# A change to a kernel

A Trainium2 kernel in raw Bass. Each change is traced through the code before it is run; then its result is given, and at the end why.

## The inputs

The reference program's inputs, by name, type and shape:

~~~text
x: float32 [4, 512, 512]
ctx_2048: float32 [4, 64, 512]
mask_BxS2_ik0: int32 [4, 64]
g_xattn: float32 [1]
g_ffn: float32 [1]
L0_xattn_Wq: float32 [512, 512]
L0_xattn_bq: float32 [512]
L0_xattn_Wk: float32 [512, 512]
L0_xattn_bk: float32 [512]
L0_xattn_Wv: float32 [512, 512]
L0_xattn_bv: float32 [512]
L0_xattn_Wo: float32 [512, 512]
L0_xattn_bo: float32 [512]
L0_xattn_ln_gamma: float32 [512]
L0_xattn_ln_beta: float32 [512]
L0_xattn_residual_scale: float32 []
L0_ffn_gate_weight: float32 [8, 512]
L0_ffn_gate_up_proj: float32 [8, 2048, 512]
L0_ffn_down_proj: float32 [8, 512, 1024]
~~~

## The kernel

This version passes the check below. Parts that the changes do not touch are left out, as marked.

~~~python
import concourse.bass as bass
from concourse import mybir
from contextlib import ExitStack
ALU = mybir.AluOpType
ACT = mybir.ActivationFunctionType
AX = mybir.AxisListType
F32 = mybir.dt.float32
F32R = mybir.dt.float32r
I32 = mybir.dt.int32
F16 = mybir.dt.float16
P = 128
H = 512
KC = H // P
NB = 4
S = 512
TT = S // P
NT = NB * TT
TOK = NB * S
T = 64
# ... lines 20 to 22 left out
E = 8
I = 1024
# ... lines 25 to 31 left out
SLOTT = MAXT + 3
# ... lines 33 to 38 left out
RING = 4
def flamingo_gated_block(nc, x, ctx_t, consts, w_attn, b_rows, w_exp, out):
    st = ExitStack()
    with st:
        def sb(name, shape, dt=F32, scope=st):
            return scope.enter_context(nc.sbuf_tensor(name, shape, dt))
        def sem(name):
            return st.enter_context(nc.semaphore(name))
        bank = [st.enter_context(nc.psum_tensor(f"bank{i}", [P, 512], F32)) for i in range(8)]
# ... lines 48 to 53 left out
        ident = sb("ident", [P, P])
        logits = sb("logits", [P, NT, E])
# ... lines 56 to 59 left out
        gate_w = cst[:, NB + 2 * KC + 3:NB + 2 * KC + 3 + KC * E].rearrange("p (k e) -> p k e", k=KC)
# ... lines 61 to 85 left out
        dh = sb("dh", [P, TT, H], F32, pa)
        xr = sb("xr", [P, TT, H], F32, pa)
# ... lines 88 to 101 left out
        ht = sb("ht", [P, 2, KC, P], F32, pa)
# ... lines 103 to 136 left out
        rsh = sb("rsh", [P, TT], F32, pa)
# ... lines 138 to 192 left out
        wload = [sem(f"attn_weights{w}_loaded") for w in range(4)]
        cload, xload, rload, crload, setup = (sem(n) for n in
            ("constants_loaded", "x_loaded", "residual_loaded", "context_loaded", "pool_setup"))
        gates_ready, w_hi_done, w_lo_done = sem("gates_ready"), sem("attn_w_hi"), sem("attn_w_lo")
        dset, row_load = sem("vector_setup"), sem("bias_rows_loaded")
        wk_load = [sem(f"key_weight_chunk{k}_loaded") for k in range(1, KC)]
        wk_h, wk_l = sem("key_weight_hi"), sem("key_weight_lo")
        wv_load = [sem(f"value_weight_chunk{k}_loaded") for k in range(1, KC)]
        wv_h, wv_l = sem("value_weight_hi"), sem("value_weight_lo")
        ln_bias, ln_stats, ln_mean, ln_var, ln_rstd, hs_done = (sem(n) for n in
            ("ln_bias", "ln_stats", "ln_mean", "ln_var", "ln_rstd", "hs_done"))
        xt_tr, xt_h, xt_l = sem("xt_transposed"), sem("xt_hi_done"), sem("xt_lo_done")
        c_h, c_l, kv_mm, kv_sb, k_h, k_l, v_h, v_l = (sem(n) for n in
            ("context_hi", "context_lo", "kv_product", "kv_biased", "k_hi_placed", "k_lo_placed",
             "v_hi_placed", "v_lo_placed"))
        q_mm, q_h, q_l = sem("q_product"), sem("q_hi_done"), sem("q_lo_done")
        s_mm, s_clip, s_exp, e_h, e_l = (sem(n) for n in
            ("scores_product", "scores_clipped", "exp_done", "exp_hi_done", "exp_lo_done"))
        pair_mm, o_ev, den_c, den_r, r_h, r_l, r_mm, o_nd, o_h, o_l = (sem(n) for n in
            ("pair_product", "context_copied", "sums_copied", "sums_inverted", "inverse_hi", "inverse_lo",
             "inverse_spread", "context_normalised", "o_hi_done", "o_lo_done"))
        o_l2, last_xb = sem("o_lo_second_half_done"), sem("last_x_with_beta")
        d_mm, dstats, dmean, dvar, drstd, dgam, xb_done, x1_done = (sem(n) for n in
            ("delta_product", "delta_stats", "delta_mean", "delta_var", "delta_rstd",
             "delta_gamma", "x_with_beta", "x1_done"))
        hstats, hmean, hvar, hrstd, hbias, h_done = (sem(n) for n in
            ("h_stats", "h_mean", "h_var", "h_rstd", "h_bias", "h_done"))
        bo_done = sem("delta_bias_split")
        h_tr, h_ev, lg_mm, lg_done = (sem(n) for n in ("h_transposed", "h_evacuated", "logits_product", "logits_done"))
# ... lines 222 to 227 stand in the diff
        w_next, w_moved = sem("slot_weights_taken"), sem("slot_weights_moved")
        tables = sem("tables_ready")
        raw_in = [sem(f"raw_piece{p}_loaded") for p in range(GU + DH)]
        gu_hi, gu_split, dn_h, dn_split = (sem(n) for n in ("gu_hi_done", "gu_split_done", "down_hi_done", "down_split_done"))
        idx_g, idx_s, gath, scat = (sem(n) for n in ("gather_index", "scatter_index", "rows_gathered", "rows_scattered"))
        gt_tr, gt_h, gt_l = sem("slot_rows_transposed"), sem("slot_rows_hi"), sem("slot_rows_lo")
        gu_mm, silu_done, hid_done, hd_tr, hd_h, hd_l = (sem(n) for n in
            ("gate_up_product", "silu_done", "hidden_done", "hidden_transposed", "hidden_hi", "hidden_lo"))
        y_mm, y_ready, y_free = sem("down_product"), sem("y_ready"), sem("y_added")
        block = st.enter_context(nc.Block())
        def product3(eng, psum, a_hi, a_lo, b_hi, b_lo, n=KC, first=True, last=True):
            for k in range(n):
                for j, (a, b) in enumerate(((a_hi, b_hi), (a_hi, b_lo), (a_lo, b_hi))):
                    mm = eng.matmul(psum, a(k), b(k), start=(first and k == 0 and j == 0),
                                    stop=(last and k == n - 1 and j == 2))
            return mm
        k_bank = (bank[0], bank[1], bank[6], bank[7])
        LAST = NB - 1
        tail_bank = (bank[4], bank[5], bank[6], bank[7])
        weight_halves = ((wk_hi[:, :, :], wk_lo[:, :, :]), (wv_hi[:, :, :], wv_lo[:, :, :]),
                         (wq_hi[:, :, :], wq_lo[:, :, :]), (wo_hi[:, :, :], wo_lo[:, :, :]))
        def h_bank(t, tail):
            return bank[t if tail else t % 2]
        def v_heads(n, q, g):
            v = v_all[g * T:g * T + T, bass.ds(n + 1 - g, 1), :].rearrange("p o (m a d) -> p (o m) a d", m=KC, a=4)
# ... lines 253 to 256 left out
        def _(sp):
            sp.dma_start(c_raw[:, :, :], ctx_t).then_inc(crload, 16)
            for k in range(KC):
                sp.dma_start(raw[:, 0, k * H:(k + 1) * H], w_attn[0][:, k * H:(k + 1) * H]).then_inc(
                    wk_load[k - 1] if k else wload[0], 16)
            for k in range(KC):
                sp.dma_start(raw[:, 1, k * H:(k + 1) * H], w_attn[1][:, k * H:(k + 1) * H]).then_inc(
                    wv_load[k - 1] if k else wload[1], 16)
            sp.dma_start(xs[:, :, :], x_b[0]).then_inc(xload, 16)
            sp.dma_start(raw[:, 2, :], w_attn[2]).then_inc(wload[2], 16)
            sp.dma_start(rows[:, :, :], b_rows.partition_broadcast(P)).then_inc(row_load, 16)
            sp.dma_start(raw[:, 3, :], w_attn[3]).then_inc(wload[3], 16)
            for t in range(TT):
                sp.sem_inc(x1_store[t], 16)
                sp.sem_inc(h_store[t], 16)
            def stores(n):
                for t in range(TT):
                    sp.wait_ge(x1_done, n * TT + t + 1)
                    sp.dma_start(out_rows[n * TT + t], xr[:, t, :]).then_inc(x1_store[t], 16)
                    sp.wait_ge(h_done, n * TT + t + 1)
                    sp.dma_start(h_rows[n * TT + t], dh[:, t, :]).then_inc(h_store[t], 16)
            def batch(b, back):
                sp.wait_ge(hs_done, b * TT + TT)
                sp.dma_start(xs[:, :, :], x_b[b + 1]).then_inc(xload, 16)
                if back:
# ... lines 282 to 288 stand in the diff
            with sp.Fori(1, LAST) as b:
                batch(b, True)
            stores(LAST - 1)
            sp.wait_ge(o_l, NT)
            sp.wait_ge(o_l2, KC)
            sp.wait_ge(e_l, NB * PAIRS)
            for p in range(2):
                sp.dma_start(raw[:, p, :], w_exp[0, p]).then_inc(raw_in[p], 16)
            sp.wait_ge(d_mm, NT)
            for p in range(2, GU):
                sp.dma_start(raw[:, p, :], w_exp[0, p]).then_inc(raw_in[p], 16)
            stores(LAST)
            for t in range(TT):
                sp.wait_ge(x1_store[t], 16 * (NB + 1))
                sp.wait_ge(h_store[t], 16 * (NB + 1))
            sp.wait_ge(lg_done, TT + NT)
            for p in range(GU, GU + DH):
                sp.dma_start(raw[:, p, :], w_exp[0, p]).then_inc(raw_in[p], 16)
            sp.wait_ge(cw_ready, 1)
            sp.dma_start(h_cw, cw[:, :, :]).then_inc(cw_store, 16)
            sp.wait_ge(gath, 16)
            with sp.Fori(1, E) as e:
                for p in range(GU):
                    sp.wait_ge(gu_split, (e - 1) * GU + p + 1)
                    sp.dma_start(raw[:, p, :], w_exp[e, p]).then_inc(raw_in[p], 16)
                for p in range(DH):
                    sp.wait_ge(dn_split, (e - 1) * DH + p + 1)
                    sp.dma_start(raw[:, GU + p, :], w_exp[e, GU + p]).then_inc(raw_in[GU + p], 16)
        @block.vector
        def _(dve):
            dve.sem_inc(hd_l, 2)
            dve.sem_inc(lg_done, TT)
            dve.wait_ge(crload, 16)
            dve.wait_ge(c_h, 1)
            dve.tensor_tensor(c_lo[:, :, :], c_raw[:, :, :], f32(c_hi[:, :, :]), ALU.subtract).then_inc(c_l, 1)
            def split_weight(w):
                hi, lo = (a.rearrange("p k n -> p (k n)") for a in weight_halves[w])
                dve.wait_ge(w_hi_done, w - 1)
                if w == 3:
                    dve.scalar_tensor_tensor(out=lo, in0=raw[:, w, :], scalar=tg[:, 2:3], in1=f32(hi),
                                             op0=ALU.mult, op1=ALU.subtract).then_inc(w_lo_done, 1)
                else:
                    dve.tensor_tensor(lo, raw[:, w, :], f32(hi), ALU.subtract).then_inc(w_lo_done, 1)
            def ln_statistics(n, tiles=range(TT)):
# ... lines 333 to 345 left out
                dve.tensor_scalar(mn_a[:, :], mv_a[:, :, 0], -1.0, None, ALU.mult)
                dve.tensor_scalar(ve_a[:, :], mv_a[:, :, 1], EPS, None, ALU.add).then_inc(ln_var, 1)
            def x_low(n, k, first=False):
                dve.wait_ge(xt_h, n * KC + k + 1)
                dve.tensor_tensor(xt_lo[:, k, :], (k_bank[k] if first else bank[k % 2])[:, :], f32(xt_hi[:, k, :]),
                                  ALU.subtract).then_inc(xt_l, 1)
            def q_low(n, m):
                dve.wait_ge(q_h, n * KC + m + 1)
                dve.scalar_tensor_tensor(out=q_lo[:, m, :], in0=bank[2 + m % 2][:, :], scalar=bcol[:, 0, m:m + 1],
                                         in1=f32(q_hi[:, m, :]), op0=ALU.add, op1=ALU.subtract).then_inc(q_l, 1)
            def k_low(n):
                for g in range(4):
# ... lines 358 to 360 left out
                    dve.tensor_tensor(kbd_lo[r, :, c], k_all[r, :, bass.ds(n * T, T)], f32(kbd_hi[r, :, c]),
                                      ALU.subtract).then_inc(k_l, 1)
            def v_low(n):
                for i in range(4):
# ... lines 365 to 367 left out
                    dve.tensor_tensor(vbd_lo[r, :, q, 2 * q + g, :], v_heads(n, q, g),
                                      f32(vbd_hi[r, :, q, 2 * q + g, :]), ALU.subtract).then_inc(v_l, 1)
            def invert_sums(n):
# ... lines 371 to 374 left out
                dve.tensor_scalar(r_two[0:LO_ROW + NH, :], rden[:, :], 1.0, None, ALU.mult).then_inc(r_h, 1)
                dve.wait_ge(r_h, n + 1)
                dve.tensor_tensor(r_two[2 * LO_ROW:3 * LO_ROW + NH, :], rden[:, :], f32(r_two[0:LO_ROW + NH, :]),
                                  ALU.subtract).then_inc(r_l, 1)
            def normalise(n, m):
                dve.wait_ge(r_mm, n * KC + m + 1)
                dve.wait_ge(o_ev, n * KC + m + 1)
                dve.tensor_tensor(o_un[:, m, :], bank[m % 2][:, :], o_un[:, m, :], ALU.mult).then_inc(o_nd, 1)
            def update_and_residual(n, u, r, last=False):
                delta = None if u is None else tail_bank[u] if last else bank[2 + u % 2]
                if r is not None:
                    dve.wait_ge(dgam, n * TT + r + 1)
                    dve.wait_ge(drstd, n * TT + r + 1)
# ... lines 388 to 393 stand in the diff
                                             in1=(xs if last else xr)[:, r, :],
                                             op0=ALU.mult, op1=ALU.add).then_inc(x1_done, 1)
                    dve.wait_ge(x1_done, n * TT + r + 1)
                    dve.bn_stats(st6h[:, r, :], xr[:, r, :]).then_inc(hstats, 1)
                if u is not None:
                    dve.wait_ge(d_mm, n * TT + u + 1)
# ... lines 400 to 405 left out
                    dve.wait_ge(hmean, n * TT + r + 1)
                    dve.tensor_scalar(veh[:, r:r + 1], mvh[:, r, 1:2], EPS, None, ALU.add).then_inc(hvar, 1)
                if u is not None:
                    plain(dve)
                    dve.wait_ge(dstats, n * TT + u + 1)
                    dve.bn_aggr(mv[:, u, :], st6[:, u, :]).then_inc(dmean, 1)
# ... lines 412 to 425 stand in the diff
                    dve.wait_ge(s_exp, b * PAIRS + s - 1)
                dve.tensor_scalar(sc[:, s % 2, :], bank[4 + s % 2][:, :], lim[:, bass.ds(b, 1)], -CLIP,
                                  ALU.min, ALU.max).then_inc(s_clip, 1)
            def scale_rows():
                dve.wait_ge(gates_ready, 1)
                dve.tensor_scalar(rows[:, 1, :], rows[:, 1, :], tg[:, 2:3], None, ALU.mult).then_inc(dset, 1)
                dve.tensor_scalar(rows[:, 2:4, :], rows[:, 2:4, :], tg[:, 0:1], None, ALU.mult).then_inc(dset, 1)
            def split_bias():
                dve.wait_ge(dset, 5)
                dve.wait_ge(setup, 22)
                dve.tensor_scalar(bo_two[0:1, :], rows[0:1, 1, :], 1.0, None, ALU.mult).then_inc(bo_done, 1)
                dve.tensor_scalar(bo_two[LO_ROW:LO_ROW + 1, :], rows[LO_ROW:LO_ROW + 1, 1, :], 1.0, None,
                                  ALU.mult).then_inc(bo_done, 1)
                dve.wait_ge(bo_done, 2)
                dve.tensor_tensor(bo_two[LO_ROW:LO_ROW + 1, :], rows[LO_ROW:LO_ROW + 1, 1, :],
                                  f32(bo_two[LO_ROW:LO_ROW + 1, :]), ALU.subtract).then_inc(bo_done, 1)
# ... lines 442 to 447 left out
            def batch(b, back):
                if back:
# ... lines 450 to 477 left out
                if back:
# ... lines 479 to 482 left out
                if not back:
# ... lines 484 to 493 left out
            for k in range(KC):
                dve.wait_ge(wk_h, k + 1)
                dve.tensor_tensor(wk_lo[:, k, :], raw[:, 0, k * H:(k + 1) * H], f32(wk_hi[:, k, :]),
                                  ALU.subtract).then_inc(wk_l, 1)
            for k in range(KC):
                dve.wait_ge(wv_h, k + 1)
                dve.tensor_tensor(wv_lo[:, k, :], raw[:, 1, k * H:(k + 1) * H], f32(wv_hi[:, k, :]),
                                  ALU.subtract).then_inc(wv_l, 1)
            ln_statistics(0)
            dve.wait_ge(kv_mm, 1)
            dve.wait_ge(cload, 16)
            for m in range(KC):
                kb = dve.tensor_scalar(k_all[:, m, :], k_bank[m][:, 0:NB * T], bcol[:, 1, m:m + 1], None, ALU.add)
                if m % 2 == 1:
                    kb.then_inc(kv_sb, 1)
            dve.tensor_scalar(tg[:, 2:3], gsc[:, 2:3], 0.0, 0.3, ALU.max, ALU.min).then_inc(dset, 1)
            dve.tensor_scalar(lim[:, :], mask_sb[:, :], 0.5, 2.0 * CLIP, ALU.is_gt, ALU.mult).then_inc(dset, 1)
            split_weight(2)
# ... lines 512 to 517 stand in the diff
            k_low(0)
            q_low(0, 0)
            dve.wait_ge(dset, 2)
            dve.tensor_scalar(lim[:, :], lim[:, :], -CLIP, None, ALU.add).then_inc(dset, 1)
            dve.wait_ge(dset, 3)
            q_low(0, 1)
            clip(0, 0, True)
# ... lines 525 to 527 left out
            def normalise_half(half, m):
# ... lines 529 to 532 left out
                dve.tensor_tensor(o_un[:, m, cols], tail_bank[m][:, cols], o_un[:, m, cols], ALU.mult).then_inc(o_nd, 1)
            def first_half_low(m):
                dve.wait_ge(o_h, LAST * KC + m + 1)
                dve.tensor_tensor(o_lo[:, m, 0:S // 2], o_un[:, m, 0:S // 2], f32(o_hi[:, m, 0:S // 2]),
                                  ALU.subtract).then_inc(o_l, 1)
# ... lines 538 to 557 left out
            for t in range(TT + 1):
                update_and_residual(LAST, t if t < TT else None, t - 1 if t > 0 else None, last=True)
            for t in range(TT):
                keep_logits(NB - 1, t)
            def split_lo(dst, hi, p, done):
                dve.tensor_tensor(dst.rearrange("p k n -> p (k n)"), raw[:, p, :],
                                  f32(hi.rearrange("p k n -> p (k n)")), ALU.subtract).then_inc(done, 1)
# ... lines 565 to 572 left out
            def bc(ap):
                return ap.to_broadcast(NE3)
            dve.wait_ge(rt_pool, 12)
            dve.wait_ge(lg_done, TT + NT)
            def bc(ap):
                return ap.to_broadcast(NE3)
# ... lines 579 to 633 left out
            link(dve.tensor_tensor(ind[:, :, :], iota_tile[:, :].unsqueeze(1).to_broadcast([P, E, SLOTT]),
                                   tend[:, :, :].to_broadcast([P, E, SLOTT]), ALU.is_ge))
            link(dve.tensor_reduce(tabf[:, :, 0], ind[:, 0:E - 1, :].rearrange("p e n -> p n e"), AX.X, ALU.add))
            link(dve.memset(tabf[:, :, 1:4], 0.0))
            link(dve.tensor_tensor(tabf[:, 0:SLOTT - 1, 1], tabf[:, 1:SLOTT, 0], tabf[:, 0:SLOTT - 1, 0], ALU.subtract))
# ... lines 639 to 645 left out
            dve.tensor_tensor(gt_lo[:, :, :].rearrange("p k n -> p (k n)"), bank[6][:, :],
                              f32(gt_hi[:, :, :].rearrange("p k n -> p (k n)")), ALU.subtract).then_inc(gt_l, 1)
# ... lines 648 to 651 left out
            with dve.Fori(0, used) as g:
                expert = dve.value_load(tile_tab[0:1, bass.ds(g, 1), 0:1].rearrange("p a b -> p (a b)"), min_val=0, max_val=E - 1)
                last = dve.value_load(tile_tab[0:1, bass.ds(g, 1), 1:2].rearrange("p a b -> p (a b)"), min_val=0, max_val=1)
                first = dve.value_load(tile_tab[0:1, bass.ds(g, 1), 2:3].rearrange("p a b -> p (a b)"), min_val=0, max_val=1)
                def hidden_lo(p):
                    dve.wait_ge(hd_h, g * GU + p + 1)
                    dve.tensor_tensor(hd_lo[:, 2 * p:2 * p + 2, :].rearrange("p k n -> p (k n)"),
                                      bank[4 + p % 2][:, 0:256],
                                      f32(hd_hi[:, 2 * p:2 * p + 2, :].rearrange("p k n -> p (k n)")),
                                      ALU.subtract).then_inc(hd_l, 1)
# ... lines 662 to 669 left out
                for p in range(GU):
                    dve.wait_ge(silu_done, g * GU + p + 1)
                    dve.tensor_tensor(hid[:, p, :], silu[:, p, :], bank[p][:, 256:512], ALU.mult).then_inc(hid_done, 1)
                    if p >= 2:
                        hidden_lo(p - 2)
                    if p < 2:
                        with dve.If(last):
# ... lines 677 to 683 left out
                dve.tensor_tensor(gt_lo[:, :, :].rearrange("p k n -> p (k n)"), bank[6][:, :],
                                  f32(gt_hi[:, :, :].rearrange("p k n -> p (k n)")), ALU.subtract).then_inc(gt_l, 1)
                with dve.If(last):
                    next_lo(2)
                    next_lo(3)
        @block.gpsimd
        def _(pool):
            pool.memset(ident[:, :], 0.0).then_inc(setup, 1)
            pool.wait_ge(setup, 1)
# ... lines 693 to 698 stand in the diff
            pool.memset(den[:, :], 1.0).then_inc(setup, 1)
            pool.wait_ge(setup, 14)
            for g in range(2):
                pool.memset(f32(hsel[g * T:g * T + T, NH - 2 + g:NH - 1 + g]), 1.0).then_inc(setup, 1)
            for i, row in enumerate((0, LO_ROW, 2 * LO_ROW, 3 * LO_ROW)):
                pool.wait_ge(setup, 16 + i)
# ... lines 705 to 711 left out
            def ln_inverse(n):
# ... lines 713 to 715 left out
                pool.tensor_tensor(nm_a[:, :], mn_a[:, :], rs_a[:, :], ALU.mult).then_inc(ln_bias, 1)
            def o_low(n, m):
                pool.wait_ge(o_h, n * KC + m + 1)
                pool.tensor_tensor(o_lo[:, m, :], o_un[:, m, :], f32(o_hi[:, m, :]), ALU.subtract).then_inc(o_l, 1)
            def add_beta(n, t):
                pool.wait_ge(rload, (n + 1) * 16)
                pool.tensor_tensor(xr[:, t, :], xr[:, t, :], rows[:, 3, :], ALU.add).then_inc(xb_done, 1)
# ... lines 723 to 725 left out
            def inverse_h(n, t):
                pool.wait_ge(hvar, n * TT + t + 1)
                pool.tensor_tensor(rsh[:, t:t + 1], veh[:, t:t + 1], mhalf[:, 0:1], ALU.pow).then_inc(hrstd, 1)
                plain(pool)
                pool.wait_ge(hrstd, n * TT + t + 1)
                pool.tensor_scalar(nmh[:, t:t + 1], mvh[:, t, 0:1], rsh[:, t:t + 1], -1.0,
                                   ALU.mult, ALU.mult).then_inc(hbias, 1)
            def ex_low(b, s):
                pool.wait_ge(e_h, b * PAIRS + s + 1)
                pool.tensor_tensor(ex_lo[:, s % RING, :], ex[:, s % 2, :], f32(ex_hi[:, s % RING, :]),
                                   ALU.subtract).then_inc(e_l, 1)
            def batch(b, back):
                if back:
# ... lines 739 to 811 left out
            for m in range(KC):
                pool.wait_ge(o_h, NT + m + 1)
                pool.tensor_tensor(o_lo[:, m, S // 2:S], o_un[:, m, S // 2:S], f32(o_hi[:, m, S // 2:S]),
                                   ALU.subtract).then_inc(o_l2, 1)
            inverse_delta(LAST - 1, 2)
            inverse_h(LAST - 1, 1)
            last_x_beta(0)
            inverse_delta(LAST - 1, 3)
            inverse_h(LAST - 1, 2)
            last_x_beta(1)
            inverse_h(LAST - 1, 3)
            for t in range(TT + 1):
                if t < TT:
                    inverse_delta(LAST, t)
                if t >= 1:
                    inverse_h(LAST, t - 1)
                if t < 2:
                    last_x_beta(t + 2)
            pool.wait_ge(rt, weight_step[0])
            pool.tensor_tensor(w_oh[:, :, :, :], oh[:, :, :, :], wk[:, :, :].unsqueeze(3).to_broadcast(NE4),
                               ALU.mult).then_inc(rt_pool, 1)
            pool.wait_ge(rt_pool, 13)
            pool.tensor_tensor(cw[:, :, :], w_oh[:, 0, :, :], w_oh[:, 1, :, :], ALU.add).then_inc(cw_ready, 1)
            pool.wait_ge(rt, tile_step[0])
            for t in range(NT):
                pool.tensor_scalar(tok_tile[:, 1, t, :], iota_tile[:, :], tile_f[:, 1, t:t + 1], tok1[:, t:t + 1],
                                   ALU.is_equal, ALU.mult).then_inc(entry_tok, 1)
            pool.wait_ge(slots, 1)
            for t in range(TT):
                pool.wait_ge(h_store[t], 16 * (NB + 1))
            pool.wait_ge(cw_store, 16)
            pool.wait_ge(pad_store, 80)
            def gather(rows):
                pool.indirect_dma_start(out=xg[:, 0:HW], out_offset=None, in_=h_dram[:, :],
                                        in_offset=bass.IndirectOffsetOnAxis(ap=rows, axis=0)
# ... lines 847 to 857 left out
            with pool.Fori(0, used) as g:
# ... lines 859 to 862 left out
                pool.tensor_copy(g_idx[:, :], slot_idx[:, bass.ds(g + 2, 1)]).then_inc(idx_g, 1)
# ... lines 864 to 867 left out
                pool.tensor_copy(s_idx[:, :], slot_idx[:, bass.ds(g, 1)]).then_inc(idx_s, 1)
# ... lines 869 to 871 left out
                pool.indirect_dma_start(out=out[:, :],
                                        out_offset=bass.IndirectOffsetOnAxis(ap=s_idx[:, 0:1], axis=0),
# ... lines 874 to 878 left out
            for t in range(TT):
                pool.wait_ge(x1_store[t], 16 * (NB + 1))
        @block.scalar
        def _(act):
            act.sem_inc(y_free, 1)
            act.wait_ge(crload, 16)
            act.activation(c_hi[:, :, :], c_raw[:, :, :], ACT.Copy).then_inc(c_h, 1)
            def split_weight(w):
                act.wait_ge(wload[w], 16)
                hi = weight_halves[w][0].rearrange("p k n -> p (k n)")
                if w == 3:
                    act.wait_ge(dset, 1)
                    act.activation(hi, raw[:, w, :], ACT.Copy, scale=tg[:, 2:3]).then_inc(w_hi_done, 1)
                else:
                    act.activation(hi, raw[:, w, :], ACT.Copy).then_inc(w_hi_done, 1)
            def normalise_x(n, tiles=range(TT)):
                act.wait_ge(ln_bias, n + 1)
                for t in tiles:
                    act.activation(hs[:, t, :], xs[:, t, :], ACT.Identity, scale=rs_a[:, t:t + 1],
                                   bias=nm_a[:, t:t + 1]).then_inc(hs_done, 1)
            def x_high(n, chunks=range(KC), first=False):
                for k in chunks:
                    act.wait_ge(xt_tr, n * KC + k + 1)
                    act.activation(xt_hi[:, k, :], (k_bank[k] if first else bank[k % 2])[:, :], ACT.Copy).then_inc(xt_h, 1)
# ... lines 903 to 906 left out
            def k_high(n):
                for g in range(4):
                    r = slice(g * HD, g * HD + HD)
                    act.activation(kbd_hi[r, :, (g % 2) * T:(g % 2) * T + T], k_all[r, :, bass.ds(n * T, T)],
                                   ACT.Copy).then_inc(k_h, 1)
            def v_high(n):
                for i in range(4):
                    q, g = i // 2, i % 2
                    act.activation(vbd_hi[g * T:g * T + T, :, q, 2 * q + g, :], v_heads(n, q, g),
                                   ACT.Copy).then_inc(v_h, 1)
            def o_high(n, m):
                act.wait_ge(o_nd, n * KC + m + 1)
                act.activation(o_hi[:, m, :], o_un[:, m, :], ACT.Copy).then_inc(o_h, 1)
            def normalise_h(n, t):
                act.wait_ge(x1_done, n * TT + t + 1)
                act.wait_ge(hbias, n * TT + t + 1)
                act.activation(dh[:, t, :], xr[:, t, :], ACT.Identity, scale=rsh[:, t:t + 1],
                               bias=nmh[:, t:t + 1]).then_inc(h_done, 1)
            def h_copy(n, t, tail=False):
                act.wait_ge(h_tr, n * TT + t + 1)
                if tail and t >= 2:
                    act.wait_ge(lg_mm, n * TT + t - 1)
                act.activation(ht[:, t % 2, :, :].rearrange("p k n -> p (k n)"), h_bank(t, tail)[:, :],
# ... lines 930 to 937 stand in the diff
                    act.wait_ge(e_l, b * PAIRS + s - 1)
                act.activation(ex[:, s % 2, :], sc[:, s % 2, :], ACT.Exp, scale=INV_SCALE).then_inc(s_exp, 1)
                act.wait_ge(s_exp, b * PAIRS + s + 1)
                if not first:
                    act.wait_ge(pair_mm, b * PAIRS + s - RING + 1)
                act.activation(ex_hi[:, s % RING, :], ex[:, s % 2, :], ACT.Copy).then_inc(e_h, 1)
            def o_copy(b, m, back):
                act.wait_ge(pair_mm, b * PAIRS + 2 * m + 2)
                if back:
                    act.wait_ge(o_l, (b - 1) * KC + m + 1)
                act.activation(o_un[:, m, :], bank[6][:, :], ACT.Copy).then_inc(o_ev, 1)
            def copy_sums(b):
                act.wait_ge(pair_mm, b * PAIRS + PAIRS)
                for half in range(2):
                    dn = act.activation(den[half * LO_ROW:half * LO_ROW + NH, :],
                                        bank[7][0:NH, half * (S // 2):(half + 1) * (S // 2)], ACT.Copy, scale=1.0 + 1e-8)
                dn.then_inc(den_c, 1)
            def batch(b, back):
                def exps(s):
                    act.wait_ge(s_clip, b * PAIRS + s + 1)
                    act.wait_ge(e_l, b * PAIRS + s - 1)
                    act.activation(ex[:, s % 2, :], sc[:, s % 2, :], ACT.Exp, scale=INV_SCALE).then_inc(s_exp, 1)
# ... lines 960 to 962 left out
                    act.activation(ex_hi[:, s % RING, :], ex[:, s % 2, :], ACT.Copy).then_inc(e_h, 1)
                if back:
                    for m in range(KC):
                        o_high(b - 1, m)
                    o_copy(b, 0, back)
                    exps(4)
                    exps(5)
                    o_copy(b, 1, back)
# ... lines 971 to 974 left out
                    normalise_h(b - 1, 0)
                    o_copy(b, 2, back)
                    x_high(b + 1, range(2, KC))
                    normalise_h(b - 1, 1)
                else:
# ... lines 980 to 982 left out
                    o_copy(b, 0, back)
# ... lines 984 to 986 left out
                    o_copy(b, 1, back)
# ... lines 988 to 990 left out
                    o_copy(b, 2, back)
# ... lines 992 to 994 left out
                if back:
                    h_copy(b - 1, 0)
                    normalise_h(b - 1, 2)
# ... lines 998 to 1005 left out
                if back:
                    normalise_h(b - 1, 3)
# ... lines 1008 to 1011 left out
                if back:
                    h_copy(b - 1, 2)
                    keep_logits(b - 1, 1)
                q_high(b + 1, 2)
                if back:
                    h_copy(b - 1, 3)
                exp_and_high(b + 1, 2)
                if back:
                    keep_logits(b - 1, 2)
                exp_and_high(b + 1, 3)
                q_high(b + 1, 3)
                if back:
                    keep_logits(b - 1, 3)
            for k in range(KC):
                act.wait_ge(wk_load[k - 1] if k else wload[0], 16)
                act.activation(wk_hi[:, k, :], raw[:, 0, k * H:(k + 1) * H], ACT.Copy).then_inc(wk_h, 1)
            act.dma_start(cst[:, :], consts).then_inc(cload, 16)
            for k in range(KC):
                act.wait_ge(wv_load[k - 1] if k else wload[1], 16)
                act.activation(wv_hi[:, k, :], raw[:, 1, k * H:(k + 1) * H], ACT.Copy).then_inc(wv_h, 1)
            split_weight(2)
            act.wait_ge(cload, 16)
# ... lines 1034 to 1049 left out
            def o_high_half(half):
                cols = slice(half * (S // 2), (half + 1) * (S // 2))
                act.wait_ge(d_mm, (LAST - 1 + half) * TT + 2 * (1 - half))
                for m in range(KC):
                    act.wait_ge(o_nd, (LAST + half) * KC + m + 1)
                    act.activation(o_hi[:, m, cols], o_un[:, m, cols], ACT.Copy).then_inc(o_h, 1)
# ... lines 1056 to 1062 left out
            exp_and_high(LAST, 7)
            o_copy(LAST, 2, True)
            copy_sums(LAST)
            o_copy(LAST, 3, True)
            normalise_h(LAST - 1, 0)
            h_copy(LAST - 1, 0)
# ... lines 1069 to 1093 stand in the diff
            first_gu(2)
            act.wait_ge(rt, diff_step[0])
            act.activation(wk[:, 1, :], wk[:, 1, :], ACT.Exp).then_inc(rt_act, 1)
            first_gu(3)
            act.wait_ge(tables, 1)
            act.wait_ge(gt_tr, 1)
            act.activation(gt_hi[:, :, :].rearrange("p k n -> p (k n)"), bank[6][:, :], ACT.Copy).then_inc(gt_h, 1)
            act.activation(w_nxt[:, :], xg[:, H:H + 1], ACT.Copy).then_inc(w_next, 1)
            act.wait_ge(w_next, 1)
            act.activation(w_cur[:, :], w_nxt[:, :], ACT.Copy).then_inc(w_moved, 1)
            used = act.value_load(n_tiles[0:1, 0:1], min_val=1, max_val=MAXT)
            act.preload_act_table(ACT.Silu)
            with act.Fori(0, used) as g:
                expert = act.value_load(tile_tab[0:1, bass.ds(g, 1), 0:1].rearrange("p a b -> p (a b)"), min_val=0, max_val=E - 1)
                last = act.value_load(tile_tab[0:1, bass.ds(g, 1), 1:2].rearrange("p a b -> p (a b)"), min_val=0, max_val=1)
                first = act.value_load(tile_tab[0:1, bass.ds(g, 1), 2:3].rearrange("p a b -> p (a b)"), min_val=0, max_val=1)
                def hidden_hi(p):
                    act.wait_ge(hd_tr, g * GU + p + 1)
                    act.activation(hd_hi[:, 2 * p:2 * p + 2, :].rearrange("p k n -> p (k n)"),
                                   bank[4 + p % 2][:, 0:256], ACT.Copy).then_inc(hd_h, 1)
# ... lines 1114 to 1121 left out
                for p in range(GU):
# ... lines 1123 to 1126 left out
                    if p < 3:
                        with act.If(last):
# ... lines 1129 to 1135 left out
                act.activation(gt_hi[:, :, :].rearrange("p k n -> p (k n)"), bank[6][:, :], ACT.Copy).then_inc(gt_h, 1)
                act.wait_ge(w_moved, g + 1)
                act.activation(w_nxt[:, :], xg[:, bass.ds(expert + last + H, 1)], ACT.Copy).then_inc(w_next, 1)
                with act.If(last):
# ... lines 1140 to 1143 left out
                act.activation(y_sb[:, :], bank[7][:, :], ACT.Copy, scale=w_cur[:, 0:1]).then_inc(y_ready, 1)
                act.wait_ge(y_ready, g + 2)
                act.wait_ge(w_next, g + 2)
                act.activation(w_cur[:, :], w_nxt[:, :], ACT.Copy).then_inc(w_moved, 1)
        @block.tensor
        def _(pe):
            pe.sem_inc(y_ready, 1)
            pe.wait_ge(setup, 2)
            def stay_busy(n, psum):
                for _ in range(n):
                    pe.transpose(psum[:, 0:P], ident[:, :], ident[:, :])
            def x_transposes(n, chunks=range(KC)):
                pe.wait_ge(hs_done, n * TT + TT)
                for k in chunks:
                    if k >= 2:
                        pe.wait_ge(xt_l, n * KC + k - 1)
                    for t in range(TT):
                        tr = pe.transpose(bank[k % 2][:, t * P:(t + 1) * P], hs[:, t, k * P:(k + 1) * P], ident[:, :])
                    tr.then_inc(xt_tr, 1)
            def first_x_transposes():
                for t in range(TT):
                    pe.wait_ge(hs_done, t + 1)
                    for k in range(KC):
                        tr = pe.transpose(k_bank[k][:, t * P:(t + 1) * P], hs[:, t, k * P:(k + 1) * P], ident[:, :])
                        if t == TT - 1:
                            tr.then_inc(xt_tr, 1)
            def q_product(n, m):
                for k in range(KC):
                    if m == 0:
                        pe.wait_ge(xt_l, n * KC + k + 1)
                    mm = product3(pe, bank[2 + m % 2][:, :], lambda _: wq_hi[:, k, m * P:(m + 1) * P],
                                  lambda _: wq_lo[:, k, m * P:(m + 1) * P], lambda _: xt_hi[:, k, :],
                                  lambda _: xt_lo[:, k, :], n=1, first=(k == 0), last=(k == KC - 1))
                mm.then_inc(q_mm, 1)
            def scores(b, m):
# ... lines 1179 to 1183 left out
                for j, (k_, q_) in enumerate(((kbd_hi, q_hi), (kbd_hi, q_lo), (kbd_lo, q_hi))):
                    for half in range(2):
                        r = slice(half * 64, half * 64 + 64)
                        mm = pe.matmul(bank[4 + half][:, :], k_[r, m, :], q_[r, m, :], start=(j == 0), stop=(j == 2))
                        if j == 2:
                            mm.then_inc(s_mm, 1)
            def pv(b, s, back):
# ... lines 1191 to 1194 left out
                if j == 0 and (m >= 1 or back):
                    pe.wait_ge(o_ev, b * KC + m)
                if s == 0 and back:
                    pe.wait_ge(den_c, b)
                product3(pe, bank[6][:, :],
                         lambda k: vbd_hi[:, m, j, :, :].rearrange("p a d -> p (a d)"),
                         lambda k: vbd_lo[:, m, j, :, :].rearrange("p a d -> p (a d)"),
                         lambda k: ex_hi[:, s % RING, :], lambda k: ex_lo[:, s % RING, :], n=1, first=(j == 0), last=(j == 1))
                at = NH - 2 - 2 * s
                for a, e_ in enumerate((ex_hi, ex_lo)):
                    mm = pe.matmul(bank[7][:, :], hsel[:, at:at + P], e_[:, s % RING, :],
                                   start=(s == 0 and a == 0), stop=(s == PAIRS - 1 and a == 1))
                mm.then_inc(pair_mm, 1)
            def spread(n, m):
                if m == 0:
                    pe.wait_ge(r_l, n + 1)
                    pe.wait_ge(lg_done, n * TT + TT)
                if m >= 2:
                    pe.wait_ge(o_nd, n * KC + m - 1)
                for half in range(2):
                    cols = slice(half * (S // 2), (half + 1) * (S // 2))
                    mm = pe.matmul(bank[m % 2][:, cols], bsel[:, half, m, :, :].rearrange("p a d -> p (a d)"), r_two[:, :],
                                   start=True, stop=True)
                mm.then_inc(r_mm, 1)
            def o_product(n, t):
                if t >= 2:
                    pe.wait_ge(dgam, n * TT + t - 1)
                for k in range(KC):
                    if t == 0:
                        pe.wait_ge(o_l, n * KC + k + 1)
                    mm = product3(pe, bank[2 + t % 2][:, :],
                                  lambda _: o_hi[:, k, t * P:(t + 1) * P], lambda _: o_lo[:, k, t * P:(t + 1) * P],
                                  lambda _: wo_hi[:, k, :], lambda _: wo_lo[:, k, :],
                                  n=1, first=(k == 0), last=False)
                pe.matmul(bank[2 + t % 2][:, :], two_rows[:, :], bo_two[:, :], start=False, stop=True).then_inc(d_mm, 1)
            def last_spread():
                pe.wait_ge(r_l, NB)
                pe.wait_ge(s_clip, NB * PAIRS)
                pe.wait_ge(o_ev, NT)
                for m in range(KC):
                    for half in range(2):
                        cols = slice(half * (S // 2), (half + 1) * (S // 2))
                        mm = pe.matmul(tail_bank[m][:, cols], bsel[:, half, m, :, :].rearrange("p a d -> p (a d)"), r_two[:, :],
                                       start=True, stop=True)
                    mm.then_inc(r_mm, 1)
            def last_o_product(t):
                pe.wait_ge(o_nd, NT + t + 1)
                if t == 2:
                    pe.wait_ge(o_l2, KC)
                for k in range(KC):
                    if t == 0:
                        pe.wait_ge(o_l, LAST * KC + k + 1)
                    mm = product3(pe, tail_bank[t][:, :],
                                  lambda _: o_hi[:, k, t * P:(t + 1) * P], lambda _: o_lo[:, k, t * P:(t + 1) * P],
                                  lambda _: wo_hi[:, k, :], lambda _: wo_lo[:, k, :],
# ... lines 1250 to 1260 stand in the diff
                for k in range(KC):
                    mm = pe.matmul(h_bank(t, tail)[:, 0:E], ht[:, t % 2, k, :], gate_w[:, k, :],
                                   start=(k == 0), stop=(k == KC - 1))
                mm.then_inc(lg_mm, 1)
            def v_product(n, psum, first=False):
                two = slice(n * T, n * T + 2 * T)
                for k in range(KC):
                    if first:
                        pe.wait_ge(wv_l, k + 1)
                    mm = product3(pe, psum[:, :], lambda _: c_hi[:, k, two], lambda _: c_lo[:, k, two],
                                  lambda _: wv_hi[:, k, :], lambda _: wv_lo[:, k, :], n=1, first=(k == 0), last=(k == KC - 1))
                mm.then_inc(kv_mm, 1)
            def first_half(b):
# ... lines 1274 to 1280 left out
                pe.wait_ge(kv_sb, 2 + NB + 1)
# ... lines 1282 to 1285 left out
            def batch(b, back):
                if back:
# ... lines 1288 to 1308 left out
                    h_transposes(b - 1, 0)
                else:
                    first_half(b)
                pv(b, 6, back)
                if back:
                    pe.wait_ge(dgam, b * TT - 1)
                q_product(b + 1, 0)
                if back:
                    pe.wait_ge(xt_l, b * KC + KC + 4)
                    h_transposes(b - 1, 1)
                    router(b - 1, 0)
                pv(b, 7, back)
                if back:
# ... lines 1322 to 1324 left out
                if back:
                    h_transposes(b - 1, 2)
                    router(b - 1, 1)
# ... lines 1328 to 1330 left out
                if back:
                    h_transposes(b - 1, 3)
                    router(b - 1, 2)
                pe.wait_ge(q_l, b * KC + KC + 2)
                q_product(b + 1, 3)
                if back:
                    router(b - 1, 3)
            stay_busy(30, bank[3])
            pe.wait_ge(c_l, 1)
            for k in range(KC):
                pe.wait_ge(wk_l, k + 1)
                for m in range(KC):
                    mm = product3(pe, k_bank[m][:, 0:NB * T], lambda _: wk_hi[:, k, m * P:(m + 1) * P],
                                  lambda _: wk_lo[:, k, m * P:(m + 1) * P], lambda _: c_hi[:, k, 0:NB * T],
                                  lambda _: c_lo[:, k, 0:NB * T], n=1, first=(k == 0), last=(k == KC - 1))
            mm.then_inc(kv_mm, 1)
            pe.wait_ge(setup, 22)
            v_product(3, bank[5], True)
# ... lines 1349 to 1354 stand in the diff
            pe.wait_ge(kv_sb, 5)
            q_product(0, 1)
            pe.wait_ge(kv_sb, 6)
            scores(0, 0)
            pe.wait_ge(q_l, 1)
            q_product(0, 2)
# ... lines 1361 to 1380 left out
            o_product(LAST - 1, 1)
            pv(LAST, 6, True)
            pv(LAST, 7, True)
            o_product(LAST - 1, 2)
            h_transposes(LAST - 1, 0)
            last_spread()
# ... lines 1387 to 1403 stand in the diff
                router(NB - 1, t, tail=True)
            stay_busy(22, bank[7])
            pe.wait_ge(rt_pool, 12)
            pe.wait_ge(rt, sel_step[0])
            selv = sel[:, :, :].rearrange("p t e -> p (t e)")
            width = (NT + 1) * E
            pe.matmul(bank[0][:, 0:width], upper[:, :], selv, start=True, stop=False, skip_group_check=True)
            for s in range(1, NT + 1):
                mm = pe.matmul(bank[0][:, s * E:width], ones[:, :], selv[:, 0:width - s * E],
                               start=False, stop=(s == NT), skip_group_check=True)
            mm.then_inc(rt_pe, 1)
            stay_busy(16, bank[7])
            for c in range(TOPK):
                for t in range(NT):
# ... lines 1418 to 1420 left out
                    mm = pe.matmul(bank[2][:, 0:SLOTT], oh_place[:, c, t, :], tok_tile[:, c, t, :],
                                   start=(c == 0 and t == 0), stop=(c == TOPK - 1 and t == NT - 1))
            mm.then_inc(rt_pe, 1)
            stay_busy(22, bank[7])
            pe.wait_ge(tables, 1)
            def slot_rows(n):
                pe.wait_ge(gath, n * 16 + 16)
                for k in range(KC):
                    tr = pe.transpose(bank[6][:, k * P:(k + 1) * P], xg[:, k * P:(k + 1) * P], ident[:, :])
                tr.then_inc(gt_tr, 1)
            slot_rows(0)
            stay_busy(6, bank[7])
            used = pe.value_load(n_tiles[0:1, 0:1], min_val=1, max_val=MAXT)
            with pe.Fori(0, used) as g:
                expert = pe.value_load(tile_tab[0:1, bass.ds(g, 1), 0:1].rearrange("p a b -> p (a b)"), min_val=0, max_val=E - 1)
                def hidden_t(p):
                    pe.wait_ge(hid_done, g * GU + p + 1)
                    pe.wait_ge(hd_l, g * GU + p + 1)
                    for c in range(2):
                        tr = pe.transpose(bank[4 + p % 2][:, c * P:(c + 1) * P], hid[:, p, c * P:(c + 1) * P], ident[:, :])
                    tr.then_inc(hd_tr, 1)
                def down(c):
# ... lines 1443 to 1448 left out
                    mm = product3(pe, bank[7][:, :], lambda k: hd_hi[:, c, :], lambda k: hd_lo[:, c, :],
                                  lambda k: dn_hi[:, c // 4, c % 4, :], lambda k: dn_lo[:, c // 4, c % 4, :],
                                  n=1, first=(c == 0), last=(c == IC - 1))
                    if c == IC - 1:
                        mm.then_inc(y_mm, 1)
# ... lines 1454 to 1502 left out
~~~

## The check

Each version is built for the chip and then run in the instruction-level simulator with its race detector on. The run must end, and the outputs must be finite and agree with the reference within bounds. A version can fail by a data race, a semaphore race, a deadlock, NaN or inf, wrong values, a read of memory that it has not written, or a refusal by the build. The simulator fills memory that was never written with NaN and refuses most reads of bytes that still belong to an earlier tile.

## Change 1, to the kernel above

~~~diff
--- before.py
+++ after.py
@@ -222,6 +222,7 @@
         x1_store = [sem(f"x1_tile{t}_stored") for t in range(TT)]
         h_store = [sem(f"h_tile{t}_stored") for t in range(TT)]
         pad_store = sem("pad_rows_stored")
+        gate_ones, gate_mm, gate_centred = (sem(n) for n in ("gate_mean_selector", "gate_mean_product", "gate_centred"))
         entry, entry_tok = sem("slot_entries_placed"), sem("slot_entries_token")
         rt, rt_pool, rt_act, rt_pe = (sem(n) for n in ("routing_vector", "routing_pool", "routing_act", "routing_product"))
         slots, cw_ready, cw_store = sem("slots_ready"), sem("combine_weights_ready"), sem("combine_weights_stored")
@@ -282,7 +283,9 @@
                     stores(b - 1)
                 for t in range(TT):
                     sp.wait_ge(x1_store[t], (b + 1) * 16)
-                if not back:
+                if back:
+                    sp.wait_ge(h_tr, b * TT)
+                else:
                     sp.wait_ge(kv_mm, 1 + NB)
                 sp.dma_start(xr[:, :, :], x_b[b]).then_inc(rload, 16)
             batch(0, False)
@@ -388,6 +391,7 @@
                     if last:
                         dve.wait_ge(last_xb, r + 1)
                         dve.wait_ge(x1_store[r], 16 * NB)
+                        dve.wait_ge(h_tr, (n - 1) * TT + r + 1)
                     else:
                         dve.wait_ge(xb_done, n * TT + r + 1)
                     dve.scalar_tensor_tensor(out=xr[:, r, :], in0=dh[:, r, :], scalar=rs[:, r:r + 1],
@@ -412,14 +416,13 @@
                     dve.wait_ge(dmean, n * TT + u + 1)
                     dve.tensor_scalar(ve[:, u:u + 1], mv[:, u, 1:2], EPS, None, ALU.add).then_inc(dvar, 1)
                     dve.wait_ge(h_store[u], (n + 1) * 16)
-                    if last:
-                        dve.wait_ge(h_tr, (n - 1) * TT + u + 1)
                     dve.scalar_tensor_tensor(out=dh[:, u, :], in0=delta[:, :], scalar=mv[:, u, 0:1],
                                              in1=rows[:, 2, :], op0=ALU.subtract, op1=ALU.mult).then_inc(dgam, 1)
             def keep_logits(n, t):
                 dve.wait_ge(lg_mm, n * TT + t + 1)
-                dve.tensor_copy(logits[:, bass.ds(n * TT + t, 1), :].rearrange("p a e -> p (a e)"),
-                                h_bank(t, True)[:, 0:E]).then_inc(lg_done, 1)
+                dve.wait_ge(hrstd, n * TT + t + 1)
+                dve.tensor_scalar(logits[:, bass.ds(n * TT + t, 1), :].rearrange("p a e -> p (a e)"),
+                                  h_bank(t, True)[:, 0:E], rsh[:, t:t + 1], None, ALU.mult).then_inc(lg_done, 1)
             def clip(b, s, first=False):
                 dve.wait_ge(s_mm, b * PAIRS + s + 1)
                 if not first:
@@ -512,6 +515,9 @@
             dve.wait_ge(row_load, 16)
             v_bias(0, (NB, 0))
             v_bias(2, (2,))
+            dve.wait_ge(gate_mm, 1)
+            dve.tensor_tensor(gate_w, gate_w, bank[2][:, 0:E].unsqueeze(1).to_broadcast([P, KC, E]),
+                              ALU.subtract).then_inc(gate_centred, 1)
             for k in range(KC):
                 x_low(0, k, True)
             v_bias(1, (1,))
@@ -693,6 +699,7 @@
             pool.affine_select(out=ident[:, :], in_=ident[:, :], compare_op=ALU.not_equal, fill=1.0,
                                base=0, pattern=[[-1, P]], channel_multiplier=1).then_inc(setup, 1)
             pool.memset(mhalf[:, :], -0.5).then_inc(setup, 1)
+            pool.memset(ht[:, 0, 0, :], 1.0 / H).then_inc(gate_ones, 1)
             for tile in (kbd_hi, kbd_lo, vbd_hi, vbd_lo, hsel, two_rows, bo_two, bsel, r_two):
                 pool.memset(f32(tile[:]), 0.0).then_inc(setup, 1)
             pool.memset(ones_s[:, :, :, :], 1.0).then_inc(setup, 1)
@@ -930,8 +937,9 @@
                                ACT.Copy).then_inc(h_ev, 1)
             def keep_logits(n, t):
                 act.wait_ge(lg_mm, n * TT + t + 1)
+                act.wait_ge(hrstd, n * TT + t + 1)
                 act.activation(logits[:, bass.ds(n * TT + t, 1), :].rearrange("p a e -> p (a e)"),
-                               h_bank(t, False)[:, 0:E], ACT.Copy).then_inc(lg_done, 1)
+                               h_bank(t, False)[:, 0:E], ACT.Copy, scale=rsh[:, t:t + 1]).then_inc(lg_done, 1)
             def exp_and_high(b, s, first=False):
                 act.wait_ge(s_clip, b * PAIRS + s + 1)
                 if not first:
@@ -1069,25 +1077,23 @@
             o_high_half(0)
             o_high_half(1)
             keep_logits(LAST - 1, 0)
+            h_copy(LAST - 1, 1)
             normalise_h(LAST - 1, 1)
-            h_copy(LAST - 1, 1)
-            normalise_h(LAST - 1, 2)
             keep_logits(LAST - 1, 1)
             h_copy(LAST - 1, 2)
+            normalise_h(LAST - 1, 2)
+            h_copy(LAST - 1, 3)
+            keep_logits(LAST - 1, 2)
             normalise_h(LAST - 1, 3)
-            keep_logits(LAST - 1, 2)
-            h_copy(LAST - 1, 3)
             keep_logits(LAST - 1, 3)
             def split_hi(dst, p, done):
                 act.activation(dst.rearrange("p k n -> p (k n)"), raw[:, p, :], ACT.Copy).then_inc(done, 1)
             def first_gu(p):
                 act.wait_ge(raw_in[p], 16)
                 split_hi(g_hi[:, p, :, :], p, gu_hi)
-            normalise_h(NB - 1, 0)
             for t in range(TT):
                 h_copy(NB - 1, t, tail=True)
-                if t < TT - 1:
-                    normalise_h(NB - 1, t + 1)
+                normalise_h(NB - 1, t)
             act.wait_ge(d_mm, NT)
             first_gu(0)
             first_gu(1)
@@ -1250,11 +1256,11 @@
                                   n=1, first=(k == 0), last=False)
                 pe.matmul(tail_bank[t][:, :], two_rows[:, :], bo_two[:, :], start=False, stop=True).then_inc(d_mm, 1)
             def h_transposes(n, t, tail=False):
-                pe.wait_ge(h_done, n * TT + t + 1)
-                if t >= 2 and not tail:
+                pe.wait_ge(x1_done, n * TT + t + 1)
+                if t >= 2 and not tail or t < 2 and tail:
                     pe.wait_ge(lg_done, n * TT + TT + t - 1)
                 for k in range(KC):
-                    tr = pe.transpose(h_bank(t, tail)[:, k * P:(k + 1) * P], dh[:, t, k * P:(k + 1) * P], ident[:, :])
+                    tr = pe.transpose(h_bank(t, tail)[:, k * P:(k + 1) * P], xr[:, t, k * P:(k + 1) * P], ident[:, :])
                 tr.then_inc(h_tr, 1)
             def router(n, t, tail=False):
                 pe.wait_ge(h_ev, n * TT + t + 1)
@@ -1349,6 +1355,11 @@
             v_product(0, bank[4])
             v_product(1, bank[3])
             pe.wait_ge(kv_sb, 2)
+            pe.wait_ge(gate_ones, 1)
+            pe.wait_ge(cload, 16)
+            for k in range(KC):
+                mm = pe.matmul(bank[2][:, 0:E], ht[:, 0, 0, :], gate_w[:, k, :], start=(k == 0), stop=(k == KC - 1))
+            mm.then_inc(gate_mm, 1)
             first_x_transposes()
             pe.wait_ge(w_lo_done, 1)
             q_product(0, 0)
@@ -1387,17 +1398,16 @@
             o_product(LAST - 1, 3)
             router(LAST - 1, 0)
             last_o_product(0)
+            h_transposes(LAST - 1, 1)
             last_o_product(1)
-            h_transposes(LAST - 1, 1)
-            last_o_product(2)
             router(LAST - 1, 1)
             h_transposes(LAST - 1, 2)
-            last_o_product(3)
+            last_o_product(2)
             router(LAST - 1, 2)
             h_transposes(LAST - 1, 3)
+            last_o_product(3)
+            router(LAST - 1, 3)
             pe.wait_ge(dgam, LAST * TT + 1)
-            stay_busy(6, tail_bank[0])
-            router(LAST - 1, 3)
             for t in range(TT):
                 h_transposes(NB - 1, t, tail=True)
                 stay_busy(6, tail_bank[0])
~~~

### Trace

1. Hunks in diff order.
- Three semaphores are added: `gate_ones`, `gate_mm`, `gate_centred`.
- SP: with `back`, the `xr` load also waits `h_tr >= b*TT`.
- DVE residual: for `last`, the `h_tr` wait moves from the `dh` write to the `xr` write.
- DVE `keep_logits`: it waits `hrstd` and scales by `rsh[:, t:t+1]`.
- DVE setup: it subtracts `bank[2][:, 0:E]` from `gate_w`.
- Pool: it sets `ht[:, 0, 0, :]` to 1/H.
- ACT `keep_logits`: the same wait and scale.
- ACT tail: copies, normalisations and logits are reordered.
- PE `h_transposes`: it reads `xr`, waits `x1_done`, and gains an `lg_done` wait for the tail tiles t < 2.
- PE setup: it forms the gate mean in bank 2.
- PE tail: `last_o_product`, transposes and routers are reordered.

2. Mathematics. Previously the router saw h = rs·(x1 − mean). Now it forms x1 @ (W − column mean of W) and scales by rs. The mean product sums k = 0..3 of a [128,128] block of 1/512 against `gate_w[:, k, :]`, so each partition of bank 2 holds the mean over all 512 rows. Subtracting it removes the row mean of x1 algebraically. No wrong value follows.

3. Gate mean: operands and first writers. `ht` is written by Pool before `gate_ones`; `gate_w` is part of `cst`, and PE waits `cload` 16. Both are F32 in SBUF and the product goes to PSUM. The DVE subtract has one PSUM input and an SBUF output, which the Trainium skill's PSUM page allows. The first product has `start=True`, and only the E columns written are read. The printed earlier PE work uses banks 0, 1, 6, 7, 3, 4, 5, so bank 2 is free there.

4. Is bank 2 overwritten before DVE reads it? `q_product(0, 0)` writes bank 2 after `pe.wait_ge(xt_l, n * KC + k + 1)`, value 1. DVE issues `x_low(0, 0)` after the centring. VectorE's queue is strict FIFO; issue order alone would not prove completion, but the subtract has the same base: `kv_sb` is raised only for odd m, which also covers the even write. The same chain puts the centred `gate_w` before any router. `gate_centred` has no waiter, which is harmless on that basis.

5. Can this setup block? PE needs `kv_sb` 2 (two increments from four k biases), `gate_ones` and `cload`; none depends on `gate_mm`. DVE waits `gate_mm` after biases of products that PE issues earlier. No cycle appears. The later ACT write to `ht` follows `h_tr` from PE, after PE's mean product, so that reuse closes.

6. `xr` reuse in the loop. PE now reads `xr`, so SP must not reload it early. At b = 1 SP waits `h_tr >= 4`, which is all of batch 0; at b = 2 it waits 8. ACT reads are covered by `stores(b - 1)` waiting `h_done`. In the tail, `dve.wait_ge(h_tr, (n - 1) * TT + r + 1)` stands before the `xr` write, and ACT's read is covered by the `h_store[u]` wait before `dgam`. Whether Pool's left-out batch body makes the longer SP wait circular cannot be seen.

7. Tail banks. Tail tile 0 uses bank 0, last holding LAST−1 tile 2. Its wait is `lg_done >= 3*4+4+0-1 = 15`: 4 initial plus 11, so tile 2 is kept. Tile 1 waits 16, so tile 3 is kept from bank 1. Could DVE's first LAST logits supply the sixteenth increment? They need `lg_mm` from a router that waits `h_ev` of `h_copy(NB - 1, 0)`, and ACT issues that after `keep_logits(LAST - 1, 3)`. That closes the semaphore question.

8. New read of `rsh`: who overwrites it? `inverse_h(n, t)` on Pool writes `rsh[:, t:t+1]` after `hvar`, and `rsh` is one [P, TT] buffer with no batch index. The former reader, `normalise_h`, raised `h_done`; its store then gated the next `dgam` through `dve.wait_ge(h_store[u], (n + 1) * 16)`. Does an equal chain exist for `keep_logits(n, t)`?

9. In the loop it does. `spread(n, 0)` has `pe.wait_ge(lg_done, n * TT + TT)`, so at n = 1 it waits 8: 4 initial plus all of batch 0. Then r_mm, o_nd, o_l, d_mm and the DVE update lead to `hvar(n, t)`. Thus `inverse_h(1, t)` follows every batch-0 logit. n = 2 closes likewise.

10. At LAST = 3, `last_spread` waits only `r_l`, `s_clip` and `o_ev`; no `lg_done`. Take tile 0. `hvar` 13 follows `x1_done` 13, which needs `dgam` 13, `drstd` 13, `last_xb` 1, `x1_store[0]` and `h_tr` 9. DVE has also waited `d_mm` 14 by then. `dgam` 13 needs `h_store[0]`, hence only `normalise_h(2, 0)`, which ACT issues before `keep_logits(LAST - 1, 0)`. `d_mm` 14 comes from `last_o_product(1)`, preceded on PE by `h_transposes(LAST - 1, 1)`, which at t = 1 not tail has no `lg_done` wait. PE's `router(LAST - 1, 0)` produces the logits but does not wait for ACT to read them. Pool's own `o_h` waits reach NT + 4, and ACT raises those in `o_high_half(1)`, before `keep_logits(LAST - 1, 0)`.

11. Could Pool's order close it? Before `inverse_h(LAST, 0)` Pool does `inverse_delta(LAST, 1)`, whose input is marked by `dvar` 14. That increment comes before the DVE wait on `h_store[1]`. So `normalise_h(2, 1)`, the first published ACT store after that logits read, is not in the chain.

12. Middle and last tiles. Tile 2: `last_o_product(3)` follows `h_transposes(LAST - 1, 3)`, waiting `lg_done` 14 (4 + 10), which proves tiles 0 and 1 only; `h_store[2]` proves `normalise_h(2, 2)`, issued before `keep_logits(LAST - 1, 2)`. Tile 3: `dgam` 16 needs `h_store[3]`, hence `normalise_h(2, 3)`, which again precedes `keep_logits(LAST - 1, 3)`; PE issues `router(LAST - 1, 3)` after `last_o_product(3)`. So ACT's `scale=rsh[:, t:t + 1]` and Pool's `pow` into the same bytes have no printed order. The `hrstd` wait orders only the earlier write before the read. DVE lines 538 to 557 and part of the Pool body are left out and could hold another wait.

13. Remaining tail progress. `x1_done` for LAST−1 tile 3 needs Pool after its `o_l2` loop, fed by `o_high_half(1)` and the second-half normalisation after `last_spread`; PE has already issued that. ACT's copy, logits and normalise order matches PE's router and transpose order. No cycle is visible.

14. Weighing. Arithmetic, setup, bank reuse and `xr` reuse close. What remains is the write-after-read on `rsh` between batch LAST−1's logits on ACT and batch LAST's `inverse_h` on Pool. It rests on missing order rather than timing, so a race detector should report it even if ACT usually reads first. The forecast is a data race, with left-out lines as the main doubt.

Verdict before the run: it fails with a data race (chance of passing: 21 in 100).

### Result

The version failed with a data race.

~~~text
RaceCondition: Single-core race (core 0)
WRITE(rsh) without proper synchronization with prior op READ(rsh) which is Activation instruction #228, but this WRITE is only synchronized with Activation instructions through #227.
Prior Instruction I-2197 : ACT Activation wait:S[h_rstd]>=9 out=[dt.float32@logits_set+64:[[128, 128], [1, 8]]] in=[dt.float32@bank0_set:[[512, 128], [1, 8]], 0, dt.float32@rsh_set:[[4, 128], [1, 1]], 0] func=ActivationFunctionType.Copy  update:S[logits_done]++1
Current Instruction I-1556 :  PL TensorTensor wait:S[h_var]>=13 out=[dt.float32@rsh_set:[[4, 128], [1, 1]]] in=[dt.float32@veh_set:[[4, 128], [1, 1]], dt.float32@mhalf_set:[[4, 128], [1, 1]]] op=AluOpType.pow  update:S[h_rstd]++1
~~~

## Trying a fix

Step 10 found this fault: READ(rsh), I-2197, waits `h_rstd` 9 and copies from bank 0, so it is batch 2, tile 0; the WRITE, I-1556, waits `h_var` 13, so it is `inverse_h(LAST, 0)`. Steps 11 and 12 extend it to tiles 1 to 3; Pool needs `lg_done` waits.

~~~diff
--- before.py
+++ after.py
@@ -832,4 +832,5 @@
                     inverse_delta(LAST, t)
                 if t >= 1:
+                    pool.wait_ge(lg_done, LAST * TT + t)
                     inverse_h(LAST, t - 1)
                 if t < 2:
~~~

Four initial counts plus eight earlier logits make 12, so waits of 13 to 16 cover the batch-2 logit of each tile before its `pow`. Those logits need only batch-2 statistics, which Pool finishes before this loop, so no printed cycle arises. DVE's later increments follow ACT's sixteenth, as step 7 shows, so the counts stay sound. Remaining risk lies in left-out lines or in a second tail fault that this one hid. Chance of passing: 87 in 100.

The patched version passed the check.

The pass shows that the added waits remove the reported race and block nothing in the simulator; the patched version was not run on a chip. The waits cure the fault, but Pool's later work now stands behind ACT's logits. "Steps 11 and 12 extend it to tiles 1 to 3" is false: they leave out tile 1. "only batch-2 statistics" is too: `router(LAST - 1, 3)` stands behind `last_o_product(3)` on PE. The printed wait of that product, `o_nd`, and the `o_l2` wait of `last_o_product(2)` before it on PE need nothing from Pool's last loop, so the patch still closes no printed cycle. The message names only tile 0; that tiles 1 to 3 need their waits rests on the printed lines, and the pass does not test it.

## Why change 1 failed

The rule: a write must follow the completion of every earlier read of its bytes, so a new reader needs a chain from its completion to that write, which waits already present may supply, as `spread` does in the loop. Before the change, the only printed reader of `rsh` outside `inverse_h` was `normalise_h`, linked through its store. The Trainium skill's architecture page calls unsynchronised access by independent engines a real hazard, so a chip could scale logits by the next batch's value; timing may hide it (not run).

The trace in hindsight. Steps 8 to 11 decided it: the missing batch index, the loop's cover by `spread`, and the absence of that cover at `last_spread`.

The recounts hold: `lg_done` 8 at `spread(1, 0)`, 15 and 16 for the reused tail banks, 14 = 4 + 10 at `h_transposes(LAST - 1, 3)`. Step 12 omits tile 1, for which the printed lines show no order either: `h_store[1]` proves only `normalise_h(LAST - 1, 1)`, and the `lg_done` wait of `h_transposes(LAST - 1, 2)` stops at 13.

Step 4 closed by analogy with `kv_sb`. Step 6 left Pool's unseen batch body open and step 12 the left-out DVE lines. The message settles that no wait hidden there orders the named pair; the pass of the patched version shows, for the simulator only, that the longer SP wait of step 6 is not circular. Whether left-out lines order tiles 1 to 3 stays open.

To carry over. When an instruction gains an operand from a buffer that is written again, trace from that new read to the next write of those bytes, and do it separately for the tail, where a loop wait such as `spread`'s `lg_done` may be missing.
